# A change to a kernel

A Trainium2 kernel in Tile for eight cores. Each change is traced through the code before it is run; then its result is given, and at the end why.

## The inputs

From the reference program:

~~~python
kernel_name = 'mk_seq_postln_d1_jaxref_r8_02c4b4'
_drawn_inputs = setup_float32
def setup_float32(seed: int=0):
    np.random.seed(seed)
    _w = jnp.asarray
    def _L0_attn_setup():
        import jax, jax.numpy as jnp
        import numpy as np
        DIM = 128
        HEADS = 16
        DIM_HEAD = DIM // HEADS
        LATENT = DIM // 4
        SCALE = DIM_HEAD ** (-0.5)
        key = jax.random.key(0)
        ks = jax.random.split(key, 8)
        B, S = (2, 256)
        init = lambda k, shape, fan_in: jax.random.normal(k, shape, jnp.float32) * fan_in ** (-0.5)
        return {'x': jax.random.normal(ks[0], (B, S, DIM), jnp.float32), 'Wq': init(ks[1], (DIM, DIM), DIM), 'bq': jnp.zeros((DIM,), jnp.float32), 'Wl': init(ks[2], (DIM, LATENT), DIM), 'bl': jnp.zeros((LATENT,), jnp.float32), 'Wk': init(ks[3], (LATENT, DIM), LATENT), 'bk': jnp.zeros((DIM,), jnp.float32), 'Wv': init(ks[4], (LATENT, DIM), LATENT), 'bv': jnp.zeros((DIM,), jnp.float32), 'Wo': init(ks[5], (DIM, DIM), DIM), 'bo': jnp.zeros((DIM,), jnp.float32)}
    _L0_attn_in = _L0_attn_setup()
    def _L0_ffn_setup():
        import jax, jax.numpy as jnp
        import numpy as np
        B, L, H, E, FF, C = (4, 256, 128, 8, 512, 2)
        key = jax.random.key(0)
        ks = jax.random.split(key, 6)
        s = 0.02
        return {'x': jax.random.normal(ks[0], (B, L, H), dtype=jnp.float32), 'Wg': jax.random.normal(ks[1], (H, E), dtype=jnp.float32) * s, 'W1': jax.random.normal(ks[2], (E, H, FF), dtype=jnp.float32) * s, 'b1': jnp.zeros((E, FF), dtype=jnp.float32), 'W2': jax.random.normal(ks[3], (E, FF, H), dtype=jnp.float32) * s, 'b2': jnp.zeros((E, H), dtype=jnp.float32)}
    _L0_ffn_in = _L0_ffn_setup()
    _d = {'L0_attn_x': _L0_attn_in['x'], 'L0_attn_Wq': _L0_attn_in['Wq'], 'L0_attn_bq': _L0_attn_in['bq'], 'L0_attn_Wl': _L0_attn_in['Wl'], 'L0_attn_bl': _L0_attn_in['bl'], 'L0_attn_Wk': _L0_attn_in['Wk'], 'L0_attn_bk': _L0_attn_in['bk'], 'L0_attn_Wv': _L0_attn_in['Wv'], 'L0_attn_bv': _L0_attn_in['bv'], 'L0_attn_Wo': _L0_attn_in['Wo'], 'L0_attn_bo': _L0_attn_in['bo'], 'L0_ffn_Wg': _L0_ffn_in['Wg'], 'L0_ffn_W1': _L0_ffn_in['W1'], 'L0_ffn_b1': _L0_ffn_in['b1'], 'L0_ffn_W2': _L0_ffn_in['W2'], 'L0_ffn_b2': _L0_ffn_in['b2']}
    _x0 = _d['L0_attn_x']
    _d['L0_attn_x'] = jax.random.normal(jax.random.fold_in(jax.random.key(0), 1), (16, 256, 128), dtype=_x0.dtype)
    del _x0
    return _d
def setup_float32(seed=0):
    import zlib
    import numpy as np
    out = dict(_drawn_inputs(seed))
    spreads = {'L0_attn_bq': (0.0, 0.436),
     'L0_attn_bl': (0.0, 0.1),
     'L0_attn_bk': (0.0, 0.8),
     'L0_attn_bv': (0.0, 0.1),
     'L0_attn_bo': (0.0, 0.1),
     'L0_ffn_b1': (0.0, 0.427),
     'L0_ffn_b2': (0.0, 0.1)}
    factors = {}
    for name, (base, spread) in spreads.items():
        noise = np.random.default_rng([zlib.crc32(name.encode()), seed]).standard_normal(out[name].shape)
        drawn = base * np.exp(spread * noise) if base else spread * noise
        out[name] = jnp.asarray(drawn.astype(out[name].dtype))
    for name, factor in factors.items():
        out[name] = (out[name] * factor).astype(out[name].dtype)
    return out
def setup_inputs():
    return {k: jnp.asarray(v).astype(jnp.bfloat16) for k, v in setup_float32(0).items()}
~~~

## The kernel

This version passes the check below. Lines that stand in the diff are not repeated here, as marked.

~~~python
import numpy as np
import ml_dtypes
import concourse.bass as bass
from concourse import mybir
BF16 = mybir.dt.bfloat16
FP16 = mybir.dt.float16
F32 = mybir.dt.float32
# ... lines 8 to 13 stand in the diff
LAT = 32
E = 8
FF = 512
K_SEL = 1024
# ... lines 18 to 24 stand in the diff
def _consts():
    p = np.arange(128)
    ident = np.eye(128, dtype=np.float32)
    cbf = ident.astype(ml_dtypes.bfloat16)
    cols = []
    for v in range(4):
        cols.append(((p % 32) // 8 == v).astype(np.float32))
    c = p % NCAND
    for i in range(NITER):
        cols.append(2.0 * (c + 1) / 17.0 ** (i + 1))
    for i in range(NITER):
        cols.append(np.full(128, 2.0 / 17.0 ** (i + 1)))
    cf = np.stack(cols, axis=1).astype(np.float32)
    cf = np.concatenate([cf, ident], axis=1).astype(np.float32)
    c16 = (p[:, None] % NCAND == np.arange(NCAND)[None, :]).astype(np.float16)
    return cbf, np.ascontiguousarray(cf), c16
def kernel(tc, ins, outs):
    nc = tc.nc
    out = outs[0]
    x_d = ins["L0_attn_x"]
    cbf_np, cf_np, c16_np = _consts()
    cbf_d = nc.inline_tensor(cbf_np, name="k_cbf")
    cf_d = nc.inline_tensor(cf_np, name="k_cf")
# ... lines 48 to 54 stand in the diff
        o_mine = wp.tile([128, 4, 128], BF16, name="o_mine")
        o_all = wp.tile([128, 8, 512], BF16, name="o_all")
# ... lines 57 to 102 stand in the diff
                nc.sync.dma_start(out=w1[:, es, :], in_=W1[es].rearrange("e h f -> h e f"))
                nc.sync.dma_start(out=w10[:, es, :],
                                  in_=W1[es, 0:1, :].rearrange("e h f -> h e f").broadcast_to([128, 4, FF]))
            for g in range(2):
# ... lines 107 to 311 stand in the diff
        for r in range(4):
            (nc.sync if r % 2 == 0 else nc.scalar).dma_start(out=ov[:, 2 * r:2 * r + 2], in_=oa[:, 2 * r:2 * r + 2])
~~~

## The check

Each version is built for the chip and then run in the instruction-level simulator with its race detector on. The run must end, and the outputs must be finite and agree with the reference within bounds. A version can fail by a data race, a semaphore race, a deadlock, NaN or inf, wrong values, a read of memory that it has not written, or a refusal by the build. The simulator fills memory that was never written with NaN and refuses most reads of bytes that still belong to an earlier tile. Tile gives a tile its slot at its first write; tiles of one tag take their slots in the order in which the code first writes them, while other ready work may be reordered; a deadlock over slots is found when the kernel is built. The race detector takes semaphore waits and drains, with what follows from them, as order. Queue order serves between TensorE's matmuls and transposes, except in the row-tile case below; on another engine it does not order a compute instruction's write after an earlier compute instruction's read, whatever the distance. It also counts as data races, when nothing orders them, two engines on one PSUM bank and 32-partition quadrant, reads included; two matmuls from different row tiles of one tiling mode into one bank and quadrant; and two Pool instructions in which different Q7 cores both read or both write the same 16 partitions, the cores being counted from each operand's start partition. A wait on an engine's compute instruction covers its earlier compute instructions. Most reads of SBUF or PSUM bytes last written under another tensor's name are refused, padding included.

## Change 1, to the kernel above

~~~diff
--- before.py
+++ after.py
@@ -8,6 +8,7 @@
 ALU = mybir.AluOpType
 ACTF = mybir.ActivationFunctionType
 AX = mybir.AxisListType
+ET = mybir.EngineType
 DIM = 128
 NH = 16
 DH = 8
@@ -18,7 +19,7 @@
 EPS = 1e-5
 SCALE = DH ** -0.5
 NCAND = 16
-NITER = 7
+NITER = 6
 GROUPS = [list(range(8))]
 def input_shard_spec():
     return {"L0_attn_x": (("core_a", "core_b", "hbm"), None, None)}
@@ -48,7 +49,8 @@
     c16_d = nc.inline_tensor(c16_np, name="k_c16")
     NCF = cf_np.shape[1]
     with tc.sbuf_pool(name="w", bufs=1) as wp, tc.sbuf_pool(name="work", bufs=4) as kp, \
-            tc.psum_pool(name="big", bufs=3) as bigp, tc.psum_pool(name="small", bufs=2) as smp:
+            tc.psum_pool(name="big", bufs=3) as bigp, tc.psum_pool(name="small", bufs=1) as smp, \
+            tc.manual_schedule(engines={ET.PE, ET.Activation, ET.DVE, ET.Pool, ET.SP}):
         a2a_in = wp.tile([128, 512], F32, name="a2a_in")
         a2a_out = wp.tile([128, 512], F32, name="a2a_out")
         tau_all = wp.tile([1, 8, 1], F32, name="tau_all")
@@ -57,46 +59,52 @@
         with tc.collective(replica_groups=GROUPS, shared_outs=[a2a_out[:], tau_all[:], o_all[:]], sems=3) as cc:
             s_a2a, s_tau, s_out = cc.sems
             x_sb = wp.tile([128, 4, 128], BF16, name="x_sb")
-            for b in range(2):
-                nc.sync.dma_start(out=x_sb[:, 2 * b:2 * b + 2, :], in_=x_d[b].rearrange("(p i) d -> p i d", i=2))
             cbf = wp.tile([128, 128], BF16, name="cbf")
-            nc.scalar.dma_start(out=cbf[:], in_=cbf_d[:, :])
             ident = cbf[:, 0:128]
             wl = wp.tile([128, LAT], BF16, name="wl")
-            nc.scalar.dma_start(out=wl[:], in_=ins["L0_attn_Wl"][:, :])
             wq = wp.tile([128, 128], BF16, name="wq")
+            wk = wp.tile([LAT + 1, 128], BF16, name="wk")
+            wv = wp.tile([LAT + 1, 128], BF16, name="wv")
+            bl = wp.tile([1, LAT], BF16, name="bl")
+            bq = wp.tile([1, 128], BF16, name="bq")
+            bo = wp.tile([1, 128], BF16, name="bo")
+            wo = wp.tile([128, 128], BF16, name="wo")
+            cf = wp.tile([128, NCF], F32, name="cf")
+            m16 = wp.tile([128, NCAND], FP16, name="m16")
+            wg = wp.tile([128, E], BF16, name="wg")
+            wg0 = wp.tile([128, E], BF16, name="wg0")
+            w1 = wp.tile([128, E, FF], BF16, name="w1")
+            w10 = wp.tile([128, E, FF], BF16, name="w10")
+            w2 = wp.tile([128, E, 4, 128], BF16, name="w2")
+            b2b = wp.tile([128, E, 128], BF16, name="b2b")
+            dum = wp.tile([1, 8], F32, name="dum")
+            ones_row = wp.tile([1, 256], BF16, name="ones_row")
+            nc.vector.memset(dum[:], 0.0)
+            nc.vector.memset(ones_row[:], 1.0)
+            def xload(eng, b):
+                eng.dma_start(out=x_sb[:, 2 * b:2 * b + 2, :], in_=x_d[b].rearrange("(p i) d -> p i d", i=2))
+            xload(nc.sync, 0)
+            nc.scalar.dma_start(out=cbf[:], in_=cbf_d[:, :])
+            nc.sync.dma_start(out=wl[:], in_=ins["L0_attn_Wl"][:, :])
             nc.scalar.dma_start(out=wq[:], in_=ins["L0_attn_Wq"][:, :])
-            wk = wp.tile([LAT + 1, 128], BF16, name="wk")
             nc.sync.dma_start(out=wk[0:LAT, :], in_=ins["L0_attn_Wk"][:, :])
-            nc.sync.dma_start(out=wk[LAT:LAT + 1, :], in_=ins["L0_attn_bk"][:].unsqueeze(0))
-            wv = wp.tile([LAT + 1, 128], BF16, name="wv")
-            nc.sync.dma_start(out=wv[0:LAT, :], in_=ins["L0_attn_Wv"][:, :])
-            nc.sync.dma_start(out=wv[LAT:LAT + 1, :], in_=ins["L0_attn_bv"][:].unsqueeze(0))
-            bq = wp.tile([128, 1], BF16, name="bq")
-            nc.gpsimd.dma_start(out=bq[:], in_=ins["L0_attn_bq"][:].unsqueeze(1))
-            bl = wp.tile([LAT, 1], BF16, name="bl")
-            nc.gpsimd.dma_start(out=bl[:], in_=ins["L0_attn_bl"][:].unsqueeze(1))
-            cf = wp.tile([128, NCF], F32, name="cf")
-            nc.gpsimd.dma_start(out=cf[:], in_=cf_d[:, :])
+            nc.sync.dma_start(out=cf[:], in_=cf_d[:, :])
+            nc.scalar.dma_start(out=wv[0:LAT, :], in_=ins["L0_attn_Wv"][:, :])
+            xload(nc.sync, 1)
+            nc.gpsimd.dma_start(out=bl[:], in_=ins["L0_attn_bl"][:].unsqueeze(0))
+            nc.gpsimd.dma_start(out=bq[:], in_=ins["L0_attn_bq"][:].unsqueeze(0))
+            nc.gpsimd.dma_start(out=wk[LAT:LAT + 1, :], in_=ins["L0_attn_bk"][:].unsqueeze(0))
+            nc.gpsimd.dma_start(out=wv[LAT:LAT + 1, :], in_=ins["L0_attn_bv"][:].unsqueeze(0))
             vmask = cf[:, 0:4]
             offc = cf[:, 4:4 + NITER]
             stepc = cf[:, 4 + NITER:4 + 2 * NITER]
             identf = cf[:, 4 + 2 * NITER:4 + 2 * NITER + 128]
-            wo = wp.tile([128, 128], BF16, name="wo")
-            nc.gpsimd.dma_start(out=wo[:], in_=ins["L0_attn_Wo"][:, :])
-            bo = wp.tile([1, 128], BF16, name="bo")
-            nc.gpsimd.dma_start(out=bo[:], in_=ins["L0_attn_bo"][:].unsqueeze(0))
-            m16 = wp.tile([128, NCAND], FP16, name="m16")
-            nc.gpsimd.dma_start(out=m16[:], in_=c16_d[:, :])
-            wg = wp.tile([128, E], BF16, name="wg")
-            nc.gpsimd.dma_start(out=wg[:], in_=ins["L0_ffn_Wg"][:, :])
-            wg0 = wp.tile([128, E], BF16, name="wg0")
-            nc.gpsimd.dma_start(out=wg0[:], in_=ins["L0_ffn_Wg"][0:1, :].partition_broadcast(128).squeeze(1)
-                                if False else ins["L0_ffn_Wg"][0:1, :].broadcast_to([128, E]))
-            w1 = wp.tile([128, E, FF], BF16, name="w1")
-            w10 = wp.tile([128, E, FF], BF16, name="w10")
-            w2 = wp.tile([128, E, 4, 128], BF16, name="w2")
-            b2b = wp.tile([128, E, 128], BF16, name="b2b")
+            nc.scalar.activation(dum[:], dum[:], ACTF.Exp)
+            nc.sync.dma_start(out=wo[:], in_=ins["L0_attn_Wo"][:, :])
+            nc.sync.dma_start(out=bo[:], in_=ins["L0_attn_bo"][:].unsqueeze(0))
+            nc.sync.dma_start(out=m16[:], in_=c16_d[:, :])
+            nc.sync.dma_start(out=wg[:], in_=ins["L0_ffn_Wg"][:, :])
+            nc.sync.dma_start(out=wg0[:], in_=ins["L0_ffn_Wg"][0:1, :].broadcast_to([128, E]))
             W1 = ins["L0_ffn_W1"]
             for g in range(2):
                 es = slice(4 * g, 4 * g + 4)
@@ -107,205 +115,388 @@
                 es = slice(4 * g, 4 * g + 4)
                 nc.sync.dma_start(out=w2[:, es], in_=ins["L0_ffn_W2"][es].rearrange("e (c p) h -> p e c h", p=128))
             nc.sync.dma_start(out=b2b[:], in_=ins["L0_ffn_b2"][:, :].unsqueeze(0).broadcast_to([128, E, 128]))
-            ones_row = wp.tile([1, 128], BF16, name="ones_row")
-            nc.vector.memset(ones_row[:], 1.0)
             ones_f = wp.tile([1, 128], F32, name="ones_f")
+            mhalf = wp.tile([128, 4], F32, name="mhalf")
+            half = wp.tile([128, 1], F32, name="half")
+            onesb = wp.tile([128, 128], BF16, name="onesb")
+            latT = wp.tile([LAT + 1, 512], BF16, name="latT")
+            vaug = wp.tile([128, 4, NH, DH + 1], BF16, name="vaug")
+            ht = wp.tile([128, 4, 128], BF16, name="ht")
+            nc.vector.memset(latT[LAT:LAT + 1, :], 1.0)
+            nc.vector.memset(vaug[:], 1.0)
+            nc.vector.memset(ht[:, :, 0:1], 1.0)
             nc.vector.memset(ones_f[:], 1.0)
-            mhalf = wp.tile([128, 4], F32, name="mhalf")
             nc.vector.memset(mhalf[:], -0.5)
-            half = wp.tile([128, 1], F32, name="half")
             nc.vector.memset(half[:], 0.5)
-            latT = wp.tile([LAT + 1, 512], BF16, name="latT")
-            nc.vector.memset(latT[LAT:LAT + 1, :], 1.0)
-            vaug = wp.tile([128, 4, NH, DH + 1], BF16, name="vaug")
-            nc.vector.memset(vaug[:], 1.0)
+            nc.vector.memset(onesb[:], 1.0)
             xT = wp.tile([128, 512], BF16, name="xT")
-            t_ps = smp.tile([128, 512], BF16, name="t_ps", tag="sm")
-            for t in range(4):
-                nc.tensor.transpose(t_ps[:, t * 128:(t + 1) * 128], x_sb[:, t, :], ident)
-            nc.vector.tensor_copy(xT[:], t_ps[:])
-            lat_ps = smp.tile([LAT, 512], F32, name="lat_ps", tag="sm")
-            nc.tensor.matmul(lat_ps[:], lhsT=wl[:], rhs=xT[:], start=True, stop=True)
-            nc.scalar.activation(latT[0:LAT, :], lat_ps[:], ACTF.Identity, bias=bl[:])
-            pr = bigp.tile([128, 2, 512], F32, name="pr", tag="bg")
-            nc.tensor.matmul(pr[:, 0, :], lhsT=wq[:], rhs=xT[:], start=True, stop=True)
-            nc.tensor.matmul(pr[:, 1, :], lhsT=wk[:], rhs=latT[:], start=True, stop=True)
             qT = wp.tile([128, 512], BF16, name="qT")
-            nc.scalar.activation(qT[:], pr[:, 0, :], ACTF.Identity, bias=bq[:])
             kT = wp.tile([128, 512], BF16, name="kT")
-            nc.vector.tensor_copy(kT[:], pr[:, 1, :])
             qm = wp.tile([128, 2, 4, 256], BF16, name="qm")
-            for b in range(2):
-                for v in range(4):
-                    nc.vector.tensor_scalar(qm[:, b, v, :], qT[:, b * 256:(b + 1) * 256], vmask[:, v:v + 1], None,
-                                            op0=ALU.mult)
-            v_ps = smp.tile([128, 4, 128], F32, name="v_ps", tag="sm")
-            for t in range(4):
-                nc.tensor.matmul(v_ps[:, t, :], lhsT=latT[:, t * 128:(t + 1) * 128], rhs=wv[:], start=True, stop=True)
-            nc.vector.tensor_copy(vaug[:, :, :, 0:DH], v_ps[:].rearrange("p t (h d) -> p t h d", h=NH))
-            wgp = wp.tile([128, E], BF16, name="wgp")
-            nc.vector.tensor_sub(wgp[:], wg[:], wg0[:])
-            wgr = wp.tile([128, E, NCAND], BF16, name="wgr")
-            nc.vector.tensor_copy(wgr[:], wgp[:].unsqueeze(2).broadcast_to([128, E, NCAND]))
-            w1p = wp.tile([128, E, FF], BF16, name="w1p")
-            for g in range(2):
-                es = slice(4 * g, 4 * g + 4)
-                nc.vector.tensor_sub(w1p[:, es, :], w1[:, es, :], w10[:, es, :])
-            nc.gpsimd.dma_start(out=w1p[0:1, :, :], in_=ins["L0_ffn_b1"][:, :].unsqueeze(0))
-            sq = wp.tile([128, E], BF16, name="sq")
-            nc.vector.tensor_mul(sq[:], wg[:], wg[:])
-            onesb = wp.tile([128, 128], BF16, name="onesb")
-            nc.vector.memset(onesb[:], 1.0)
-            nrm_ps = smp.tile([128, E], F32, name="nrm_ps", tag="sm")
-            nc.tensor.matmul(nrm_ps[:], lhsT=onesb[:], rhs=sq[:], start=True, stop=True)
-            bnd2 = wp.tile([128, 1], F32, name="bnd2")
-            nc.vector.tensor_reduce(bnd2[:], nrm_ps[:], axis=AX.X, op=ALU.max)
-            nc.vector.tensor_scalar(bnd2[:], bnd2[:], 128.0 * 1.05, 1e-12, op0=ALU.mult, op1=ALU.add)
-            bnd = wp.tile([128, 1], F32, name="bnd")
-            nc.gpsimd.tensor_tensor(bnd[:], bnd2[:], half[:], op=ALU.pow)
-            off = wp.tile([128, NITER], F32, name="off")
-            nc.vector.tensor_scalar(off[:], offc, bnd[:], None, op0=ALU.mult)
-            step = wp.tile([128, NITER], F32, name="step")
-            nc.vector.tensor_scalar(step[:], stepc, bnd[:], None, op0=ALU.mult)
-            def layernorm(src, n, dsts, tag):
-                st = kp.tile([128, n, 6], F32, name="st" + tag)
-                mv = kp.tile([128, n, 2], F32, name="mv" + tag)
-                for i in range(n):
-                    nc.vector.bn_stats(st[:, i, :], src[:, i, :])
-                    nc.vector.bn_aggr(mv[:, i, :], st[:, i, :])
-                ve = kp.tile([128, n], F32, name="ve" + tag)
-                nc.vector.tensor_scalar(ve[:], mv[:, :, 1], EPS, None, op0=ALU.add)
-                rs = kp.tile([128, n], F32, name="rs" + tag)
-                nc.gpsimd.tensor_tensor(rs[:], ve[:], mhalf[:, 0:n], op=ALU.pow)
-                for i in range(n):
-                    for d in dsts:
-                        nc.vector.tensor_scalar(d(i), src[:, i, :], mv[:, i, 0:1], rs[:, i:i + 1],
-                                                op0=ALU.subtract, op1=ALU.mult)
             h_sb = wp.tile([128, 4, 128], BF16, name="h_sb")
-            ht = wp.tile([128, 4, 128], BF16, name="ht")
             hT = wp.tile([128, 4, 128], BF16, name="hT")
-            for b in range(2):
-                pv = smp.tile([128, 2, NH, DH + 1], F32, name="pv", tag="sm")
-                first = True
-                for jb in range(2):
-                    blk = 2 * b + jb
-                    for rp in range(2):
-                        for vp in range(2):
-                            s_ps = bigp.tile([128, 2, 2, 256], F32, name="s_ps", tag="bg")
-                            for ri in range(2):
-                                r = 2 * rp + ri
-                                rows = slice(32 * r, 32 * r + 32)
-                                nc.tensor.matmul(s_ps[:, ri], lhsT=kT[rows, blk * 128:(blk + 1) * 128],
-                                                 rhs=qm[rows, b, 2 * vp:2 * vp + 2, :], start=True, stop=True)
-                            pt = kp.tile([128, 2, 2, 256], BF16, name="pt")
-                            nc.scalar.activation(pt[:], s_ps[:], ACTF.Exp, scale=SCALE)
-                            for ri in range(2):
-                                for vi in range(2):
-                                    h = 4 * (2 * rp + ri) + 2 * vp + vi
-                                    for ib in range(2):
-                                        nc.tensor.matmul(pv[:, ib, h, :], lhsT=pt[:, ri, vi, ib * 128:(ib + 1) * 128],
-                                                         rhs=vaug[:, blk, h, :], start=first, stop=(jb == 1),
-                                                         skip_group_check=True)
-                                        first = False
+            def tok(b):
+                return slice(b * 256, (b + 1) * 256)
+            def proj_x(b, tag):
+                t_ps = smp.tile([128, 256], BF16, name="t_ps", tag=tag)
+                for i in range(2):
+                    nc.tensor.transpose(t_ps[:, i * 128:(i + 1) * 128], x_sb[:, 2 * b + i, :], ident)
+                nc.vector.tensor_copy(xT[:, tok(b)], t_ps[:])
+            def proj_lat(b, tag, eng):
+                lat_ps = smp.tile([LAT, 256], F32, name="lat_ps", tag=tag)
+                nc.tensor.matmul(lat_ps[:], lhsT=wl[:], rhs=xT[:, tok(b)], start=True, stop=False)
+                nc.tensor.matmul(lat_ps[:], lhsT=bl[:], rhs=ones_row[:], start=False, stop=True)
+                if eng is nc.scalar:
+                    nc.scalar.copy(latT[0:LAT, tok(b)], lat_ps[:])
+                else:
+                    nc.vector.tensor_copy(latT[0:LAT, tok(b)], lat_ps[:])
+            def proj_q(b, dst, eng):
+                nc.tensor.matmul(dst, lhsT=wq[:], rhs=xT[:, tok(b)], start=True, stop=False)
+                nc.tensor.matmul(dst, lhsT=bq[:], rhs=ones_row[:], start=False, stop=True)
+                if eng is nc.scalar:
+                    nc.scalar.copy(qT[:, tok(b)], dst)
+                else:
+                    nc.vector.tensor_copy(qT[:, tok(b)], dst)
+            def proj_k(b, dst):
+                nc.tensor.matmul(dst, lhsT=wk[:], rhs=latT[:, tok(b)], start=True, stop=True)
+                nc.vector.tensor_copy(kT[:, tok(b)], dst)
+            def mask_q(b, v):
+                nc.vector.tensor_scalar(qm[:, b, v, :], qT[:, tok(b)], vmask[:, v:v + 1], None, op0=ALU.mult)
+            def proj_v(b, tag):
+                v_ps = smp.tile([128, 2, 128], F32, name="v_ps", tag=tag)
+                for i in range(2):
+                    t = 2 * b + i
+                    nc.tensor.matmul(v_ps[:, i, :], lhsT=latT[:, t * 128:(t + 1) * 128], rhs=wv[:],
+                                     start=True, stop=True)
+                nc.vector.tensor_copy(vaug[:, 2 * b:2 * b + 2, :, 0:DH],
+                                      v_ps[:].rearrange("p t (h d) -> p t h d", h=NH))
+            UNITS = [(b, jb, rp, vp) for b in range(2) for jb in range(2) for vp in range(2) for rp in range(2)]
+            s_tiles, p_tiles, pvs = {}, {}, {}
+            def scores(g):
+                b, jb, rp, vp = UNITS[g]
+                blk = 2 * b + jb
+                s_ps = bigp.tile([128, 2, 2, 256], F32, name="s_ps", tag="bg")
+                s_tiles[g] = s_ps
+                for ri in range(2):
+                    r = 2 * rp + ri
+                    rows = slice(32 * r, 32 * r + 32)
+                    nc.tensor.matmul(s_ps[:, ri], lhsT=kT[rows, blk * 128:(blk + 1) * 128],
+                                     rhs=qm[rows, b, 2 * vp:2 * vp + 2, :], start=True, stop=True)
+            def expo(g):
+                pt = kp.tile([128, 2, 2, 256], BF16, name="pt")
+                p_tiles[g] = pt
+                nc.scalar.activation(pt[:], s_tiles.pop(g)[:], ACTF.Exp, scale=SCALE)
+            def pvmul(g):
+                b, jb, rp, vp = UNITS[g]
+                blk = 2 * b + jb
+                first = g % 8 == 0
+                if first:
+                    pvs[b] = smp.tile([128, 2, NH, DH + 1], F32, name="pv", tag="B" if b == 0 else "A")
+                pv, pt = pvs[b], p_tiles.pop(g)
+                for ri in range(2):
+                    for vi in range(2):
+                        h = 4 * (2 * rp + ri) + 2 * vp + vi
+                        for ib in range(2):
+                            nc.tensor.matmul(pv[:, ib, h, :], lhsT=pt[:, ri, vi, ib * 128:(ib + 1) * 128],
+                                             rhs=vaug[:, blk, h, :], start=first, stop=(jb == 1),
+                                             skip_group_check=True)
+                            first = False
+            ats, ys, mvs, rss = {}, {}, {}, {}
+            def att_norm(b):
+                pv = pvs.pop(b)
                 rec = kp.tile([128, 2, NH], F32, name="rec")
                 nc.vector.reciprocal(rec[:], pv[:, :, :, DH])
                 at = kp.tile([128, 2, 128], BF16, name="at")
                 nc.vector.tensor_tensor(at[:].rearrange("p i (h d) -> p i h d", h=NH), pv[:, :, :, 0:DH],
                                         rec[:].unsqueeze(3).broadcast_to([128, 2, NH, DH]), op=ALU.mult)
-                aT_ps = smp.tile([128, 2, 128], BF16, name="aT_ps", tag="sm")
-                for i in range(2):
-                    nc.tensor.transpose(aT_ps[:, i, :], at[:, i, :], ident)
+                ats[b] = at
+            def att_T(b, tag):
+                aT_ps = smp.tile([128, 2, 128], BF16, name="aT_ps", tag=tag)
+                for i in range(2):
+                    nc.tensor.transpose(aT_ps[:, i, :], ats[b][:, i, :], ident)
                 aT = kp.tile([128, 2, 128], BF16, name="aT")
                 nc.vector.tensor_copy(aT[:], aT_ps[:])
-                y_ps = smp.tile([128, 2, 128], F32, name="y_ps", tag="sm")
-                for i in range(2):
-                    nc.tensor.matmul(y_ps[:, i, :], lhsT=aT[:, i, :], rhs=wo[:], start=True, stop=False)
-                    nc.tensor.matmul(y_ps[:, i, :], lhsT=ones_row[:], rhs=bo[:], start=False, stop=False)
-                    nc.tensor.matmul(y_ps[:, i, :], lhsT=ident, rhs=x_sb[:, 2 * b + i, :], start=False, stop=True)
-                layernorm(y_ps, 2, [lambda i: h_sb[:, 2 * b + i, :]], "a")
-                nc.vector.tensor_copy(ht[:, 2 * b:2 * b + 2, :], h_sb[:, 2 * b:2 * b + 2, :])
-                nc.vector.memset(ht[:, 2 * b:2 * b + 2, 0:1], 1.0)
-                hT_ps = smp.tile([128, 2, 128], BF16, name="hT_ps", tag="sm")
+                ats[b] = aT
+            def att_out(b, tag):
+                y_ps = smp.tile([128, 2, 128], F32, name="y_ps", tag=tag)
+                ys[b] = y_ps
+                aT = ats.pop(b)
+                for i in range(2):
+                    nc.tensor.matmul(y_ps[:, i, :], lhsT=ident, rhs=x_sb[:, 2 * b + i, :], start=True, stop=False)
+                    nc.tensor.matmul(y_ps[:, i, :], lhsT=ones_row[:, 0:128], rhs=bo[:], start=False, stop=False)
+                    nc.tensor.matmul(y_ps[:, i, :], lhsT=aT[:, i, :], rhs=wo[:], start=False, stop=True)
+            def ln_stats(src, key):
+                st = kp.tile([128, 2, 6], F32, name="st")
+                mv = kp.tile([128, 2, 2], F32, name="mv")
+                for i in range(2):
+                    nc.vector.bn_stats(st[:, i, :], src[:, i, :])
+                for i in range(2):
+                    nc.vector.bn_aggr(mv[:, i, :], st[:, i, :])
+                ve = kp.tile([128, 2], F32, name="ve")
+                nc.vector.tensor_scalar(ve[:], mv[:, :, 1], EPS, None, op0=ALU.add)
+                rs = kp.tile([128, 2], F32, name="rs")
+                nc.gpsimd.tensor_tensor(rs[:], ve[:], mhalf[:, 0:2], op=ALU.pow)
+                mvs[key], rss[key] = mv, rs
+            def att_ln(b):
+                ln_stats(ys[b], b)
+            def att_ht(b):
+                for i in range(2):
+                    nc.vector.tensor_scalar(ht[:, 2 * b + i, 1:128], ys[b][:, i, 1:128], mvs[b][:, i, 0:1],
+                                            rss[b][:, i:i + 1], op0=ALU.subtract, op1=ALU.mult)
+            def att_h(b):
+                for i in range(2):
+                    nc.vector.tensor_scalar(h_sb[:, 2 * b + i, :], ys[b][:, i, :], mvs[b][:, i, 0:1],
+                                            rss[b][:, i:i + 1], op0=ALU.subtract, op1=ALU.mult)
+            def ht_T(b, tag):
+                hT_ps = smp.tile([128, 2, 128], BF16, name="hT_ps", tag=tag)
                 for i in range(2):
                     nc.tensor.transpose(hT_ps[:, i, :], ht[:, 2 * b + i, :], ident)
                 nc.vector.tensor_copy(hT[:, 2 * b:2 * b + 2, :], hT_ps[:])
             hTf = hT[:].rearrange("p t k -> p (t k)")
-            l_ps = smp.tile([128, 512], F32, name="l_ps", tag="sm")
-            nc.tensor.matmul(l_ps[:], lhsT=wgr[:].rearrange("p e c -> p (e c)"), rhs=hTf, start=True, stop=True)
-            nc.vector.tensor_copy(a2a_in[:], l_ps[:])
-            inc = cc.remote_dma_broadcast_einops(a2a_out[:], a2a_in[:], remote_sem=s_a2a,
-                                                 rearrange="R (S c) f -> S (R c) f")
-            cc.wait_inc(s_a2a, inc, acquire=[a2a_out[:]])
-            lt_ps = smp.tile([128, 4, 128], F32, name="lt_ps", tag="sm")
-            for t in range(4):
-                nc.tensor.transpose(lt_ps[:, t, :], a2a_in[:, t * 128:(t + 1) * 128], identf)
+            def logits(b, tag):
+                l_ps = smp.tile([128, 256], F32, name="l_ps", tag=tag)
+                nc.tensor.matmul(l_ps[:], lhsT=wgr[:].rearrange("p e c -> p (e c)"), rhs=hTf[:, tok(b)],
+                                 start=True, stop=True)
+                nc.vector.tensor_copy(a2a_in[:, tok(b)], l_ps[:])
             lt = wp.tile([128, 4, E], F32, name="lt")
-            nc.vector.tensor_copy(lt[:], lt_ps[:].rearrange("p t (e c) -> p t e c", c=NCAND)[:, :, :, 0])
-            sg = wp.tile([128, 4, E], F32, name="sg")
-            nc.scalar.activation(sg[:], lt[:], ACTF.Tanh, scale=0.5)
-            nc.vector.tensor_scalar(sg[:], sg[:], 0.5, 0.5, op0=ALU.mult, op1=ALU.add)
-            lo = kp.tile([128, 1], F32, name="lo")
-            nc.vector.tensor_scalar(lo[:], bnd[:], -1.0, None, op0=ALU.mult)
-            cand = kp.tile([128, 1], F32, name="cand")
-            nc.vector.tensor_add(cand[:], lo[:], off[:, 0:1])
+            def logits_T(b, tag):
+                lt_ps = smp.tile([128, 2, E], F32, name="lt_ps", tag=tag)
+                for i in range(2):
+                    t = 2 * b + i
+                    nc.tensor.matmul(lt_ps[:, i, :], lhsT=a2a_in[:, t * 128:(t + 1) * 128],
+                                     rhs=identf.rearrange("p (e c) -> p e c", c=NCAND)[:, :, 0],
+                                     start=True, stop=True)
+                nc.vector.tensor_copy(lt[:, 2 * b:2 * b + 2, :], lt_ps[:])
+            wgp = wp.tile([128, E], BF16, name="wgp")
+            wgr = wp.tile([128, E, NCAND], BF16, name="wgr")
+            w1p = wp.tile([128, E, FF], BF16, name="w1p")
+            sq = wp.tile([128, E], BF16, name="sq")
+            bnd2 = wp.tile([128, 1], F32, name="bnd2")
+            bnd = wp.tile([128, 1], F32, name="bnd")
+            off = wp.tile([128, NITER], F32, name="off")
+            step = wp.tile([128, NITER], F32, name="step")
+            def prep_gate(tag):
+                nc.vector.tensor_sub(wgp[:], wg[:], wg0[:])
+                nc.vector.tensor_copy(wgr[:], wgp[:].unsqueeze(2).broadcast_to([128, E, NCAND]))
+                nc.vector.tensor_mul(sq[:], wg[:], wg[:])
+                nrm_ps = smp.tile([128, E], F32, name="nrm_ps", tag=tag)
+                nc.tensor.matmul(nrm_ps[:], lhsT=onesb[:], rhs=sq[:], start=True, stop=True)
+                nc.vector.tensor_reduce(bnd2[:], nrm_ps[:], axis=AX.X, op=ALU.max)
+                nc.vector.tensor_scalar(bnd2[:], bnd2[:], 128.0 * 1.05, 1e-12, op0=ALU.mult, op1=ALU.add)
+                nc.gpsimd.tensor_tensor(bnd[:], bnd2[:], half[:], op=ALU.pow)
+                nc.vector.tensor_scalar(off[:], offc, bnd[:], None, op0=ALU.mult)
+                nc.vector.tensor_scalar(step[:], stepc, bnd[:], None, op0=ALU.mult)
+            def prep_w1(e):
+                nc.vector.tensor_sub(w1p[:, e, :], w1[:, e, :], w10[:, e, :])
+            FU = [(b, e) for b in range(2) for e in range(E)]
+            u_tiles, h_tiles = {}, {}
+            ysb = wp.tile([128, E, 4, 128], BF16, name="ysb")
+            def ffn1(f):
+                b, e = FU[f]
+                u_ps = bigp.tile([128, 4, 256], F32, name="u_ps", tag="bg")
+                u_tiles[f] = u_ps
+                for c in range(4):
+                    nc.tensor.matmul(u_ps[:, c, :], lhsT=w1p[:, e, c * 128:(c + 1) * 128], rhs=hTf[:, tok(b)],
+                                     start=True, stop=True)
+            def gelu(f):
+                hid = kp.tile([128, 4, 256], BF16, name="hid")
+                h_tiles[f] = hid
+                nc.scalar.activation(hid[:], u_tiles.pop(f)[:], ACTF.Gelu)
+            y2s = {}
+            def ffn2(f, tag):
+                b, e = FU[f]
+                hid = h_tiles.pop(f)
+                y2 = smp.tile([128, 2, 128], F32, name="y2", tag=tag)
+                y2s[f] = y2
+                for i in range(2):
+                    for c in range(4):
+                        nc.tensor.matmul(y2[:, i, :], lhsT=hid[:, c, i * 128:(i + 1) * 128], rhs=w2[:, e, c, :],
+                                         start=(c == 0), stop=(c == 3))
+            def ffn_ev(f):
+                b, e = FU[f]
+                nc.vector.tensor_tensor(ysb[:, e, 2 * b:2 * b + 2, :], y2s.pop(f)[:],
+                                        b2b[:, e, :].unsqueeze(1).broadcast_to([128, 2, 128]), op=ALU.add)
             cmp = wp.tile([128, 512], FP16, name="cmp")
-            for it in range(NITER):
+            srch = {}
+            def search_init():
+                lo = kp.tile([128, 1], F32, name="lo")
+                nc.vector.tensor_scalar(lo[:], bnd[:], -1.0, None, op0=ALU.mult)
+                cand = kp.tile([128, 1], F32, name="cand")
+                nc.vector.tensor_add(cand[:], lo[:], off[:, 0:1])
+                srch["lo"], srch["cand"] = lo, cand
+            def search_count(it):
                 cnt = kp.tile([128, 1], FP16, name="cnt")
                 with nc.allow_low_precision(reason="counts up to 512 are exact in fp16"):
-                    nc.vector.tensor_scalar(cmp[:], a2a_out[:], cand[:], 0.0, op0=ALU.is_ge, op1=ALU.add,
+                    nc.vector.tensor_scalar(cmp[:], a2a_out[:], srch["cand"][:], 0.0, op0=ALU.is_ge, op1=ALU.add,
                                             accum_out=cnt[:])
-                n_ps = smp.tile([128, NCAND], F32, name="n_ps", tag="sm")
+                n_ps = smp.tile([128, NCAND], F32, name="n_ps", tag="A")
                 nc.tensor.matmul(n_ps[:], lhsT=cnt[:].broadcast_to([128, 128]), rhs=m16[:], start=True, stop=True)
+                srch["n"] = n_ps
+                if it + 1 < NITER:
+                    base = kp.tile([128, 1], F32, name="base")
+                    nc.vector.tensor_add(base[:], srch["lo"][:], off[:, it + 1:it + 2])
+                    srch["base"] = base
+            def search_update(it):
                 ge = kp.tile([128, NCAND], F32, name="ge")
                 nn = kp.tile([128, 1], F32, name="nn")
-                nc.vector.tensor_scalar(ge[:], n_ps[:], float(K_SEL) - 0.5, 0.0, op0=ALU.is_ge, op1=ALU.add,
+                nc.vector.tensor_scalar(ge[:], srch["n"][:], float(K_SEL) - 0.5, 0.0, op0=ALU.is_ge, op1=ALU.add,
                                         accum_out=nn[:])
-                nlo = kp.tile([128, 1], F32, name="lo")
-                nc.vector.scalar_tensor_tensor(nlo[:], nn[:], step[:, it:it + 1], lo[:], op0=ALU.mult, op1=ALU.add)
-                lo = nlo
                 if it + 1 < NITER:
                     cand = kp.tile([128, 1], F32, name="cand")
-                    nc.vector.tensor_add(cand[:], lo[:], off[:, it + 1:it + 2])
-            tau_m = wp.tile([1, 1], F32, name="tau_m")
-            nc.vector.tensor_copy(tau_m[:], lo[0:1, :])
-            inc = cc.remote_dma_broadcast_einops(tau_all[:], tau_m[:], remote_sem=s_tau, repeat="R p f -> S p R f")
-            cc.wait_inc(s_tau, inc, acquire=[tau_all[:]])
-            ysb = wp.tile([128, E, 4, 128], BF16, name="ysb")
-            for e in range(E):
-                hid = kp.tile([128, 4, 512], BF16, name="hid")
-                for cp in range(2):
-                    u_ps = bigp.tile([128, 2, 512], F32, name="u_ps", tag="bg")
-                    for ci in range(2):
-                        c = 2 * cp + ci
-                        nc.tensor.matmul(u_ps[:, ci, :], lhsT=w1p[:, e, c * 128:(c + 1) * 128], rhs=hTf,
-                                         start=True, stop=True)
-                    nc.scalar.activation(hid[:, 2 * cp:2 * cp + 2, :], u_ps[:], ACTF.Gelu)
-                y2 = smp.tile([128, 4, 128], F32, name="y2", tag="sm")
-                for t in range(4):
-                    for c in range(4):
-                        nc.tensor.matmul(y2[:, t, :], lhsT=hid[:, c, t * 128:(t + 1) * 128], rhs=w2[:, e, c, :],
-                                         start=(c == 0), stop=(c == 3))
-                nc.vector.tensor_tensor(ysb[:, e], y2[:], b2b[:, e, :].unsqueeze(1).broadcast_to([128, 4, 128]),
-                                        op=ALU.add)
-            tb_ps = smp.tile([128, E], F32, name="tb_ps", tag="sm")
-            nc.tensor.matmul(tb_ps[:], lhsT=ones_f[:], rhs=tau_all[:].rearrange("p r f -> p (r f)"),
-                             start=True, stop=True)
-            gm = wp.tile([128, 4, E], F32, name="gm")
-            nc.vector.tensor_tensor(gm[:], lt[:], tb_ps[:].unsqueeze(1).broadcast_to([128, 4, E]), op=ALU.is_ge)
-            gb = wp.tile([128, 4, E], BF16, name="gb")
-            nc.vector.tensor_tensor(gb[:], gm[:], sg[:], op=ALU.mult)
-            z_ps = smp.tile([128, 4, 128], F32, name="z_ps", tag="sm")
-            for t in range(4):
-                dg = kp.tile([128, E, 128], BF16, name="dg")
-                nc.vector.tensor_tensor(dg[:], ident.unsqueeze(1).broadcast_to([128, E, 128]),
-                                        gb[:, t, :].unsqueeze(2).broadcast_to([128, E, 128]), op=ALU.mult)
-                nc.tensor.matmul(z_ps[:, t, :], lhsT=ident, rhs=h_sb[:, t, :], start=True, stop=False)
-                for e in range(E):
-                    nc.tensor.matmul(z_ps[:, t, :], lhsT=dg[:, e, :], rhs=ysb[:, e, t, :], start=False,
-                                     stop=(e == E - 1))
-            layernorm(z_ps, 4, [lambda i: o_mine[:, i, :]], "f")
+                    nc.vector.scalar_tensor_tensor(cand[:], nn[:], step[:, it:it + 1], srch["base"][:],
+                                                   op0=ALU.mult, op1=ALU.add)
+                    srch["cand"] = cand
+                nlo = kp.tile([128, 1], F32, name="lo")
+                nc.vector.scalar_tensor_tensor(nlo[:], nn[:], step[:, it:it + 1], srch["lo"][:],
+                                               op0=ALU.mult, op1=ALU.add)
+                srch["lo"] = nlo
+            def search_send():
+                inc = cc.remote_dma_broadcast_einops(tau_all[:], srch["lo"][0:1, :], remote_sem=s_tau,
+                                                     repeat="R p f -> S p R f")
+                cc.wait_inc(s_tau, inc, acquire=[tau_all[:]])
+            sg = wp.tile([128, 4, E], F32, name="sg")
+            gb = wp.tile([128, 4, E], F32, name="gb")
+            zs = {}
+            def gates():
+                tb_ps = smp.tile([128, E], F32, name="tb_ps", tag="A")
+                nc.tensor.matmul(tb_ps[:], lhsT=ones_f[:], rhs=tau_all[:].rearrange("p r f -> p (r f)"),
+                                 start=True, stop=True)
+                gm = wp.tile([128, 4, E], F32, name="gm")
+                nc.vector.tensor_tensor(gm[:], lt[:], tb_ps[:].unsqueeze(1).broadcast_to([128, 4, E]), op=ALU.is_ge)
+                nc.vector.tensor_tensor(gb[:], gm[:], sg[:], op=ALU.mult)
+            def gate_sig():
+                nc.scalar.activation(sg[:], lt[:], ACTF.Tanh, scale=0.5)
+                nc.vector.tensor_scalar(sg[:], sg[:], 0.5, 0.5, op0=ALU.mult, op1=ALU.add)
+            dgs = {}
+            def diag(b, eng):
+                for i in range(2):
+                    t = 2 * b + i
+                    dg = kp.tile([128, E, 128], BF16, name="dg")
+                    dgs[t] = dg
+                    for e in range(E):
+                        if e < 6:
+                            nc.vector.tensor_scalar(dg[:, e, :], ident, gb[:, t, e:e + 1], None, op0=ALU.mult)
+                        else:
+                            nc.scalar.activation(dg[:, e, :], ident, ACTF.Copy, scale=gb[:, t, e:e + 1])
+            def combine(b, tag):
+                z_ps = smp.tile([128, 2, 128], F32, name="z_ps", tag=tag)
+                zs[b] = z_ps
+                for i in range(2):
+                    t = 2 * b + i
+                    nc.tensor.matmul(z_ps[:, i, :], lhsT=ident, rhs=h_sb[:, t, :], start=True, stop=False)
+                    for e in range(E):
+                        nc.tensor.matmul(z_ps[:, i, :], lhsT=dgs[t][:, e, :], rhs=ysb[:, e, t, :], start=False,
+                                         stop=(e == E - 1))
+            def final(b):
+                z = zs[b]
+                ln_stats(z, 2 + b)
+                for i in range(2):
+                    nc.vector.tensor_scalar(o_mine[:, 2 * b + i, :], z[:, i, :], mvs[2 + b][:, i, 0:1],
+                                            rss[2 + b][:, i:i + 1], op0=ALU.subtract, op1=ALU.mult)
+            proj_x(0, "A")
+            qk0 = bigp.tile([128, 2, 512], F32, name="qk0", tag="bg")
+            proj_lat(0, "B", nc.vector)
+            proj_q(0, qk0[:, 0, 0:256], nc.scalar)
+            proj_k(0, qk0[:, 1, 0:256])
+            mask_q(0, 0)
+            mask_q(0, 1)
+            scores(0)
+            scores(1)
+            mask_q(0, 2)
+            mask_q(0, 3)
+            proj_v(0, "A")
+            def prep1(g):
+                if g == 0:
+                    proj_x(1, "A")
+                elif g == 1:
+                    proj_lat(1, "A", nc.vector)
+                elif g == 2:
+                    qk1 = smp.tile([128, 2, 256], F32, name="qk1", tag="A")
+                    proj_q(1, qk1[:, 0, :], nc.vector)
+                    proj_k(1, qk1[:, 1, :])
+                elif g == 3:
+                    for v in range(4):
+                        mask_q(1, v)
+                    proj_v(1, "A")
+                elif g == 4:
+                    prep_gate("A")
+                elif g == 8:
+                    att_norm(0)
+                    for e in range(2):
+                        prep_w1(e)
+                elif g == 9:
+                    att_T(0, "B")
+                elif g == 10:
+                    att_out(0, "B")
+                    att_ln(0)
+                    prep_w1(2)
+                    prep_w1(3)
+                    att_ht(0)
+                    att_h(0)
+                elif g == 13:
+                    ht_T(0, "B")
+                elif g == 14:
+                    logits(0, "B")
+                    for e in range(4, E):
+                        prep_w1(e)
+                elif g == 15:
+                    logits_T(0, "B")
+            for g in range(16):
+                expo(g)
+                if g + 2 < 16:
+                    scores(g + 2)
+                if g < 15:
+                    pvmul(g)
+                prep1(g)
+                if g == 3:
+                    pass
+            nc.gpsimd.dma_start(out=w1p[0:1, :, :], in_=ins["L0_ffn_b1"][:, :].unsqueeze(0))
+            ffn1(0)
+            pvmul(15)
+            att_norm(1)
+            nc.scalar.activation(dum[:], dum[:], ACTF.Gelu)
+            ffn1(1)
+            att_T(1, "A")
+            def tail1(f):
+                if f == 0:
+                    att_out(1, "A")
+                    att_ln(1)
+                    att_ht(1)
+                elif f == 2:
+                    ht_T(1, "B")
+                    logits(1, "B")
+                    att_h(1)
+                    inc = cc.remote_dma_broadcast_einops(a2a_out[:], a2a_in[:], remote_sem=s_a2a,
+                                                         rearrange="R (S c) f -> S (R c) f")
+                    cc.wait_inc(s_a2a, inc, acquire=[a2a_out[:]])
+                elif f == 3:
+                    logits_T(1, "A")
+                    search_init()
+                elif f == 4:
+                    gate_sig()
+            for f in range(16):
+                gelu(f)
+                if f + 2 < 16:
+                    ffn1(f + 2)
+                tail1(f)
+                if 5 <= f < 5 + NITER:
+                    search_count(f - 5)
+                ffn2(f, "B")
+                ffn_ev(f)
+                if 5 <= f < 5 + NITER:
+                    search_update(f - 5)
+                if f == 4 + NITER:
+                    search_send()
+                if f == 14:
+                    gates()
+                    diag(0, None)
+                    combine(0, "A")
+            final(0)
+            diag(1, None)
+            combine(1, "B")
+            final(1)
             inc = cc.remote_dma_broadcast_einops(o_all[:], o_mine[:].rearrange("p t h -> p (t h)"), remote_sem=s_out,
-                                                 repeat="R p f -> S p (R f)" if False else "R p f -> S p R f")
+                                                 repeat="R p f -> S p R f")
             cc.wait_inc(s_out, inc, acquire=[o_all[:]])
         ov = out[:, :, :].rearrange("(r b) (p i) d -> p r b (i d)", r=8, b=2, i=2)
         oa = o_all[:].rearrange("p r (b f) -> p r b f", b=2)
~~~

### Trace

1. The diff, hunk by hunk.
 - `ET = mybir.EngineType` is added; `NITER` goes from 7 to 6, which narrows `cf`, `off` and `step`.
 - Pool `small` goes to `bufs=1` with tags "A" and "B", and `tc.manual_schedule` covers five engines.
 - Loads are reordered; `bq` and `bl` become rows `[1, n]`; `ones_row` grows to 256; `dum` is new.
 - Memsets are hoisted, among them column 0 of `ht`.
 - Projections, attention, norms, router logits, FFN and combine become functions on 256-token halves; the search becomes functions too.
 - The main sequence interleaves them: 16 attention units, then 16 FFN units; the three sends keep `s_a2a`, `s_tau`, `s_out`.

2. PSUM space. `big` holds three tiles of `[128,2,2,256]` F32, 4 KiB or two banks each: 6 banks. Tags A and B take one bank each. The total is 8 of 8. The largest small tile is `qk1`, 2*256*4 = 2048 bytes, exactly a bank; `pv` is 288*4 = 1152 bytes. It fits.

3. Does the code-order schedule meet a cycle on "bg"? First writes run `qk0`, s0, s1, then s2 at g=0. s2 takes the slot of `qk0`, whose reads (`nc.scalar.copy`, `tensor_copy`) are written earlier. At g=1, s3 needs s0, read by `expo(0)`. At g=13, s15 needs s12, read by `expo(12)`. `ffn1(0)` needs s13, `ffn1(1)` s14, and `ffn1(2)` at f=0 s15, all already read. At f=13, u15 needs u12, read by `gelu(12)`. Every release precedes the claim in code order.

4. The same question for tag A, with a single slot. The order is `t_ps`, `v_ps`, `t_ps`, `lat_ps`, `qk1`, `v_ps`, `nrm_ps` (g=4), `pv` of b=1 (first write at `pvmul(8)`), `aT_ps`, `y_ps` (f=0), `lt_ps` (f=3), six `n_ps` (f=5 to 10), `tb_ps` and `z_ps` (f=14). `pv` of b=1 lives from g=8 to `att_norm(1)`; between them `prep1` uses only "B". `y_ps` lives until `att_h(1)` at f=2, before `lt_ps` at f=3. Each `n_ps` is read by `search_update` in its own trip.

5. Tag B: `lat_ps`, `pv` of b=0 (g=0 to `att_norm(0)` at g=8), `aT_ps` g=9, `y_ps` g=10 with all its readers there, `hT_ps` g=13, `l_ps` g=14, `lt_ps` g=15, then `y2` for f=0 and 1. At f=2 `hT_ps` follows `ffn_ev(1)`, then `l_ps`, then y2(2). After f=15 `z_ps` of b=1 follows `ffn_ev(15)`. No tile waits on a later line.

6. Are values written before use? `scores(0)` and `scores(1)` have vp=0, because rp is the inner loop of `UNITS`, and need masks 0 and 1; `scores(2)` needs masks 2 and 3, written before the loop. `scores(8)` runs at g=6, and `qT`, `kT`, `qm` of b=1 are written by g=3. `ffn1(0)` reads `hTf[:, 0:256]`, written at g=13; `ffn1(8)` at f=6 reads the half written at f=2. `w1p` is filled over g=8, 10 and 14, then row 0 receives `b1` by the Pool DMA before `ffn1(0)` in code order.

7. Does `ht` have unwritten bytes? `att_ht` writes columns 1:128 only; `nc.vector.memset(ht[:, :, 0:1], 1.0)` writes the rest under the same name. `vaug` column 8 and `latT` row 32 also keep their early ones. Closed.

8. Accumulation groups. In `pv`, `first` is true once per g%8==0, so one start clears the bank and the other heads' columns overwrite on clear bits and add at jb=1. The Trainium skill's PSUM page allows exactly this when groups use disjoint columns. In `qk1` the K matmul starts in the bank where Q is finished; clearing bits leaves data, and Q is copied first in code order. `y_ps` starts with the residual for each i and completes it before the next i.

9. Bank collisions and row tiles. `scores` sends ri=0 and ri=1 to separate banks of `s_ps`, 512 F32 each, so two row tiles never share one; slot reuse goes through the ACT read. K=1 bias matmuls and K=128 ones share a bank, but they are not row tiles of one tiling mode. `qk0` keeps Q in bank 0 and K in bank 1.

10. Operands. `lhsT=bq` `[1,128]` with `ones_row` `[1,256]` gives the bias on every token. `logits_T` multiplies F32 `a2a_in` by columns 0, 16, ..., 112 of `identf`, giving `[128,8]`; `cf` has 4+6+6+128 = 144 columns and `identf` begins at 16. `gb` is F32, fit as a scalar operand in `diag`, where the ACT form uses `scale=gb[...]`. Pool's `pow` works only on SBUF. No DVE instruction has two PSUM inputs.

11. Does six iterations spoil the threshold? The interval is 2*bnd/17^6. With gate columns of squared norm near 0.05, bnd is about 2.6, so the width is about 2e-7. Logits have deviation near 0.22, so 4096 tokens lie about 1.7e-4 apart near the cut. A token within the interval is improbable. Also `base` + nn*step equals the new lo plus its offset, up to rounding.

12. Buffers of `kp`, four slots. `lo` has seven tiles; each is last read when the next is made, and the final one by `search_send`. `dg` has four tiles, `mv` and `rs` four uses each. `hid` and `pt` are consumed in the same trip, except pt(15), consumed right after the loop.

13. Semaphores across cores. Each of the three is incremented by one send and waited on once. The a2a send at f=2 follows both halves of `a2a_in`; the wait acquires `a2a_out` before `search_count(0)` at f=5. `search_send` at f=10 precedes `gates` at f=14. Every core sends before waiting, so no cross-core circle appears. The later Pool `pow` calls in `final` come after these waits.

14. Weighing. Slot order, coverage, accumulation and collectives close. The riskiest new access is the one-slot reuse of tag A by `pv` of b=1 across g=8 to 15, closed by `prep1` using "B" from g=9 onward. A residual doubt lies in the shorter search and the scaled `Copy`. The forecast is a pass.

Verdict before the run: it passes the check (chance of passing: 86 in 100).

### Result

The version passed the check.

## Why change 1 passed

A near version deadlocked:

~~~text
concourse.bass_interp.DeadlockException: Deadlock detected!
Tile hT_ps_590 (needed by I-591, InstMatmult from kernel.py::253) is waiting for a slot of tag 'A' of pool 'small' (bufs=1); all of that tag's slots are held by y_ps_537.
If the tiles on a line above must be live at the same time, raise bufs= for their tag or give some of them another tag.
Core 0, ins I-592, InstMatmult from kernel.py::253 deadlocked waiting for instruction I-591, InstMatmult from kernel.py::253 to start in instruction I-592
Core 0, ins I-593, InstTensorCopy from kernel.py::254 deadlocked waiting for instruction I-591, InstMatmult from kernel.py::253 to complete in instruction I-593
[cut]
~~~

From that version to this one:

~~~diff
--- before.py
+++ after.py
@@ -464,6 +464,6 @@
                     att_ht(1)
                 elif f == 2:
-                    ht_T(1, "A")
-                    logits(1, "A")
+                    ht_T(1, "B")
+                    logits(1, "B")
                     att_h(1)
                     inc = cc.remote_dma_broadcast_einops(a2a_out[:], a2a_in[:], remote_sem=s_a2a,
~~~

The place where the near version broke is f=2 in `tail1`. The small pool has `bufs=1`, so tags "A" and "B" hold one tile each. `att_out(1, "A")` at f=0 puts `y_ps` of b=1 in A, and its last reader is `att_h(1)`, written at f=2 after `ht_T(1, "B")` and `logits(1, "B")`. `tc.manual_schedule` names all five engines, and the message fits code order being kept on them: I-593, the copy in `ht_T`, waits for the transpose I-591, and `att_h(1)` is written behind that copy for the same engine.

With "A" in those two calls, the transpose into `hT_ps` would need the slot that `y_ps` still holds, while the read that frees it comes later in the code. The near version's message says this: `hT_ps_590` waits for a slot of tag 'A', "all of that tag's slots are held by y_ps_537". The two versions differ only in those tag letters.

With "B", `hT_ps` follows `y2` of f=1, whose one reader, `ffn_ev(1)`, is written earlier; `l_ps` follows the copy into `hT`, and `y2` of f=2 follows the copy into `a2a_in`. `lt_ps` takes A at f=3, after `att_h(1)`. The rule, one slot per tag claimed in code order, comes from the message and the statement of the check.

On a chip. No chip run of this version is shown, and a pass in the simulator leaves that open.

The trace in hindsight. Steps 4 and 5 decided it: `y_ps` lives in A "until `att_h(1)` at f=2", and `hT_ps` follows `ffn_ev(1)` in B.

Step 14 is right that `prep1` using "B" from g=9 onward protects `pv` of b=1, but its ranking of risks passes over the place where the near version broke: `y_ps` of b=1 at f=2, protected by `ht_T(1, "B")` and `logits(1, "B")`.

Step 13 is false where it says that the `pow` calls in `final` "come after these waits": the send and the wait on `s_out` are written after `final(1)`. Nor does a `cc.wait_inc` written as here hold Pool or any other engine; it declares a count, and this core's later reads and writes of the acquired buffer wait for it.

Step 12's "`lo` has seven tiles; each is last read when the next is made" counts rightly, one initial and six updates, but `base` is also made from `lo`; that read is written earlier in the trip.

Step 11 rests on estimated logit spread. The pass settles its doubt and that about the scaled `Copy` for these inputs in the simulator.

To carry over. When hand-ordered code in Tile gives a PSUM tag a single slot, list for each tag the tiles by first write and check that the last reader of each is written before the next tile's first write, late readers such as `att_h(1)` included.
